# A change to a kernel

A Trainium2 kernel in Tile for eight cores. Each change is traced through the code before it is run; then its result is given, and at the end why.

## The inputs

From the reference program:

~~~python
kernel_name = 'mk_seq_postln_d1_jaxref_r4_66ff6c'
~~~

The reference program's inputs, by name, type and shape, before any split over the cores:

~~~text
L0_attn_hidden_states: bfloat16 [1, 2048, 512]
L0_attn_w_qa: bfloat16 [384, 512]
L0_attn_q_a_ln_w: bfloat16 [384]
L0_attn_w_qb: bfloat16 [3072, 384]
L0_attn_w_kva: bfloat16 [192, 512]
L0_attn_kv_a_ln_w: bfloat16 [128]
L0_attn_w_kvb: bfloat16 [4096, 128]
L0_attn_w_o: bfloat16 [512, 2048]
L0_ffn_weight: bfloat16 [512, 512]
L0_ffn_scale_weight: bfloat16 [512]
L0_ffn_bias: bfloat16 [512]
~~~

## The kernel

This version passes the check below.

~~~python
import numpy as np
import concourse.bass as bass
from concourse import mybir
from concourse.libnrt import PhysicalAddress
from concourse.replica_groups import get_dma_mask_from_physical, logical_to_physical_core_id
F32 = mybir.dt.float32
BF16 = mybir.dt.bfloat16
ACT = mybir.ActivationFunctionType
ALU = mybir.AluOpType
AX = mybir.AxisListType
GROUPS = [list(range(8))]
def input_shard_spec():
    return {}
def _tables():
    import ml_dtypes
    inv_freq = 1.0 / 10000.0 ** (np.arange(0, 64, 2, dtype=np.float32) / 64)
    t = np.arange(2048, dtype=np.float32)
    fr = np.outer(t, inv_freq.astype(np.float32)).astype(np.float32)
    cos, sin = np.cos(fr), np.sin(fr)
    ktab = np.concatenate([cos, sin], axis=1).reshape(8, 2, 128, 64).transpose(0, 2, 1, 3).reshape(8, 128, 128)
    qtab = np.zeros((8, 2, 128, 256), np.float32)
    for i in range(8):
        rows = np.arange(256) * 8 + i
        c, s = cos[rows].T, sin[rows].T
        qtab[i] = np.concatenate([c, c, c, c], axis=0), np.concatenate([s, s, s, s], axis=0)
    k = np.arange(128)[:, None]
    j = np.arange(16)[None, :]
    mask = np.stack([(k <= 8 * j + i) for i in range(8)]).astype(np.float32)
    cmn = np.eye(128).astype(ml_dtypes.bfloat16)
    rank = np.broadcast_to(np.arange(8, dtype=np.float32)[:, None, None], (8, 128, 16))
    percore = np.concatenate([ktab, mask, rank, qtab[:, 0], qtab[:, 1]], axis=2).astype(ml_dtypes.bfloat16)
    return cmn, percore
def kernel(tc, ins, outs):
    nc = tc.nc
    cmn_np, percore_np = _tables()
    cmn_d = nc.inline_tensor(cmn_np, name="cmntab")
    percore_d = nc.inline_tensor(percore_np, name="coretab")
    x = ins["L0_attn_hidden_states"]
    w_qa, w_qb = ins["L0_attn_w_qa"], ins["L0_attn_w_qb"]
    w_kva, w_kvb, w_o = ins["L0_attn_w_kva"], ins["L0_attn_w_kvb"], ins["L0_attn_w_o"]
    q_ln, kv_ln = ins["L0_attn_q_a_ln_w"], ins["L0_attn_kv_a_ln_w"]
    f_w, f_s, f_b = ins["L0_ffn_weight"], ins["L0_ffn_scale_weight"], ins["L0_ffn_bias"]
    out = outs[0]
    FULL = 4096
    LMIN, LMAX = 2.0 ** -60, 2.0 ** 60
    SCALE = 192.0 ** -0.5
    with (
        tc.tile_pool(name="cst", bufs=1) as cst,
        tc.tile_pool(name="wrk", bufs=2) as wrk,
        tc.tile_pool(name="wr1", bufs=1) as wr1,
        tc.tile_pool(name="pp", bufs=3) as pp,
        tc.psum_pool(name="psS", bufs=4) as psS,
        tc.tile_pool(name="pp1", bufs=5) as pp1,
        tc.psum_pool(name="psO", bufs=1) as psO,
        tc.psum_pool(name="psM", bufs=1) as psM,
    ):
        xkv = wr1.tile([128, 2, 512], BF16, name="Pn")
        wkva = wr1.tile([128, 2, 512], BF16, name="far")
        cmn = cst.tile([128, 128], BF16, name="cmn")
        ident = cmn[:]
        xq = cst.tile([128, 2, 512], BF16, name="xq")
        wqa = cst.tile([128, 3, 512], BF16, name="wqa")
        ctab = cst.tile([128, 672], BF16, name="ctab")
        kt = ctab[:, 0:128].rearrange("p (b d) -> p b d", b=2)
        mk, rank_col, qcos, qsin = ctab[:, 128:144], ctab[:, 144:145], ctab[:, 160:416], ctab[:, 416:672]
        kvln = cst.tile([128, 128], BF16, name="kvln")
        qln = cst.tile([128, 3], BF16, name="qln")
        wqbn = cst.tile([128, 16, 384], BF16, name="wqbn")
        wqbp = cst.tile([128, 8, 384], BF16, name="wqbp")
        wkb = cst.tile([128, 16, 128], BF16, name="wkb")
        wvl = cst.tile([128, 2, 128], BF16, name="wvl")
        wol = cst.tile([128, 4, 256], BF16, name="wol")
        fw = cst.tile([128, 4, 512], BF16, name="fw")
        fs = cst.tile([128, 4], BF16, name="fs")
        fb = cst.tile([1, 512], BF16, name="fb")
        eps6 = cst.tile([128, 1], F32, name="eps6")
        eps5 = cst.tile([128, 1], F32, name="eps5")
        ones = cst.tile([128, 128], BF16, name="ones")
        warm = cst.tile([128, 512], BF16, name="warm")
        nc.scalar.preload_act_table_set("natural_log_exp_and_others")
        nc.vector.memset(ones[:], 1.0)
        nc.vector.memset(warm[:], 0.0)
        nc.vector.memset(eps6[:], 1e-6)
        zf = cst.tile([128, 1026], BF16, name="zf")
        zfin = cst.tile([128, 8, 1026], BF16, name="zfin")
        cnt = cst.tile([1, 8], F32, name="cnt")
        nc.vector.memset(zf[:, 1024:1026], 0.0)
        nc.vector.memset(eps5[:], 1e-5)
        nc.sync.dma_start(out=wkva[:, 0, :], in_=w_kva[0:128, :])
        nc.sync.dma_start(out=wkva[0:64, 1, :], in_=w_kva[128:192, :])
        nc.gpsimd.dma_start(out=cmn[:], in_=cmn_d[:, :])
        nc.gpsimd.dma_start(out=kvln[:], in_=kv_ln[:].unsqueeze(0).partition_broadcast(128))
        nc.gpsimd.dma_start(out=qln[:], in_=q_ln[:].rearrange("(j p) -> p j", p=128))
        pid = nc.partition_id()
        xrow = x[0]
        xint = xrow.rearrange("(b p i) d -> i p b d", b=2, p=128, i=8)
        xblk = xrow.rearrange("(i b p) d -> i p b d", i=8, b=2, p=128)
        nc.sync.dma_start(out=xkv[:], in_=xblk[bass.ds(pid, 1)].squeeze(0))
        nc.sync.dma_start(out=wqa[:], in_=w_qa[:, :].rearrange("(j p) d -> p j d", p=128))
        nc.sync.dma_start(out=xq[:], in_=xint[bass.ds(pid, 1)].squeeze(0))
        nc.sync.dma_start(out=ctab[:], in_=percore_d[bass.ds(pid, 1)].squeeze(0))
        wqb3 = w_qb[:, :].rearrange("(h r) q -> r h q", r=192)
        wqbe = w_qb[:, :].rearrange("(p e r) q -> e r p q", e=2, r=192)
        wkvb3 = w_kvb[:, :].rearrange("(h r) q -> r h q", r=256)
        def load_heads(eng, lo, n):
            hs = slice(lo, lo + n)
            ps = slice(lo // 2, (lo + n) // 2)
            eng.dma_start(out=wqbn[:, hs, :], in_=wqb3[0:128, hs, :])
            eng.dma_start(out=wkb[:, hs, :], in_=wkvb3[0:128, hs, :])
            for e in range(2):
                eng.dma_start(out=wqbp[64 * e:64 * e + 64, ps, :], in_=wqbe[e, 128:192, ps, :])
        load_heads(nc.sync, 0, 4)
        load_heads(nc.sync, 4, 4)
        wt = psS.tile([128, 512], F32, name="S")
        for _ in range(9):
            nc.tensor.matmul(wt[:], lhsT=ones[:], rhs=warm[:], start=True, stop=True)
        def transpose_x(src, name):
            dst = cst.tile([128, 4, 256], BF16, name=name)
            for half in range(2):
                ps = psS.tile([128, 2, 256], BF16, name="S")
                for k in range(2):
                    for b in range(2):
                        c = 2 * half + k
                        nc.tensor.transpose(ps[:, k, b * 128:(b + 1) * 128], src[:, b, c * 128:(c + 1) * 128], ident)
                if half:
                    nc.scalar.copy(dst[:, 2:4], ps[:])
                else:
                    nc.vector.tensor_copy(dst[:, 0:2], ps[:])
            return dst
        wkvaT = cst.tile([128, 4, 192], BF16, name="wkvaT")
        ps = psO.tile([128, 4, 192], BF16, name="oA")
        for k in range(4):
            nc.tensor.transpose(ps[:, k, 0:128], wkva[:, 0, k * 128:(k + 1) * 128], ident)
            nc.tensor.transpose(ps[:, k, 128:192], wkva[0:64, 1, k * 128:(k + 1) * 128], ident[0:64, 0:64])
        nc.vector.tensor_copy(wkvaT[:], ps[:])
        xkvT = transpose_x(xkv, "xkvT")
        kv = psO.tile([128, 2, 192], F32, name="oB")
        for b in range(2):
            for k in range(4):
                nc.tensor.matmul(kv[:, b, :], lhsT=xkvT[:, k, b * 128:(b + 1) * 128], rhs=wkvaT[:, k, :],
                                 start=(k == 0), stop=(k == 3))
        ssk = wrk.tile([128, 2], F32, name="ssk")
        junk = wr1.tile([128, 128], F32, name="junk")
        for b in range(2):
            nc.scalar.activation(junk[:], kv[:, b, 0:128], ACT.Square, accum_out=ssk[:, b:b + 1])
        rk = wrk.tile([128, 2], F32, name="rk")
        nc.scalar.activation(rk[:], ssk[:], ACT.Ln, bias=eps6[:], scale=1.0 / 128)
        nc.scalar.activation(rk[:], rk[:], ACT.Exp, scale=-0.5)
        pay = cst.tile([128, 768], BF16, name="pay")
        payK = pay[:, 0:512].rearrange("p (a b k) -> p a b k", a=2, b=2)
        payV = pay[:, 512:768].rearrange("p (b v) -> p b v", b=2)
        t1 = wr1.tile([128, 2, 2, 32], F32, name="t1")
        t2 = wr1.tile([128, 2, 2, 32], F32, name="t2")
        kp = kv[:, :, 128:192].rearrange("p b (a d) -> p b a d", a=2)
        kh = wr1.tile([128, 2, 4, 32], BF16, name="kh")
        nc.vector.tensor_mul(t1[:], kp, kt[:, :, 0:32].unsqueeze(2).broadcast_to([128, 2, 2, 32]))
        nc.vector.tensor_mul(t2[:], kp, kt[:, :, 32:64].unsqueeze(2).broadcast_to([128, 2, 2, 32]))
        nc.vector.tensor_sub(kh[:, :, 0], t1[:, :, 0], t2[:, :, 1])
        nc.vector.tensor_add(kh[:, :, 1], t1[:, :, 1], t2[:, :, 0])
        nc.vector.tensor_add(kh[:, :, 2], t1[:, :, 1], t2[:, :, 0])
        nc.vector.tensor_sub(kh[:, :, 3], t2[:, :, 1], t1[:, :, 0])
        ps = psM.tile([128, 2, 128], BF16, name="m")
        for b in range(2):
            nc.tensor.transpose(ps[:, b, :], kh[:, b].rearrange("p a d -> p (a d)"), ident)
        nc.vector.tensor_copy(payK[:, 1], ps[:])
        ps = psM.tile([128, 2, 128], BF16, name="y")
        for b in range(2):
            nc.vector.scalar_tensor_tensor(payV[:, b, :], kv[:, b, 0:128], rk[:, b:b + 1], kvln[:], ALU.mult, ALU.mult)
            nc.tensor.transpose(ps[:, b, :], payV[:, b, :], ident)
        nc.vector.tensor_copy(payK[:, 0], ps[:])
        nc.gpsimd.memset(zfin[:], 0.0)
        kvall = cst.tile([128, 8, 768], BF16, name="kvall")
        with tc.collective(replica_groups=GROUPS, shared_outs=[kvall[:]], sems=1) as cc:
            (recv,) = cc.sems
            inc = cc.remote_dma_broadcast_einops(kvall[:], pay[:], remote_sem=recv, repeat="R p f -> S p R f")
            with tc.issue_after(cc.last_trigger.ins):
                load_heads(nc.gpsimd, 8, 4)
                load_heads(nc.gpsimd, 12, 4)
                nc.gpsimd.dma_start(
                    out=wvl[:],
                    in_=w_kvb[:, :].rearrange("(i h r) q -> i r h q", i=8, h=2, r=256)[bass.ds(pid, 1)].squeeze(0)[128:256],
                )
                nc.gpsimd.dma_start(
                    out=wol[:],
                    in_=w_o[:, :].rearrange("(t p) (i c) -> i p t c", p=128, i=8)[bass.ds(pid, 1)].squeeze(0),
                )
                nc.gpsimd.dma_start(out=fs[:], in_=f_s[:].rearrange("(t p) -> p t", p=128))
                nc.gpsimd.dma_start(out=fb[:], in_=f_b[:].unsqueeze(0))
                nc.gpsimd.dma_start(out=fw[:], in_=f_w[:, :].rearrange("(t p) d -> p t d", p=128))
            cc.wait_inc(recv, inc, acquire=[kvall[:]])
        wqaT = cst.tile([128, 4, 384], BF16, name="wqaT")
        for j in range(3):
            ps = psS.tile([128, 4, 128], BF16, name="S")
            for k in range(4):
                nc.tensor.transpose(ps[:, k, :], wqa[:, j, k * 128:(k + 1) * 128], ident)
            (nc.vector.tensor_copy if j == 1 else nc.scalar.copy)(wqaT[:, :, j * 128:(j + 1) * 128], ps[:])
        xqT = transpose_x(xq, "xqT")
        sq = wr1.tile([128, 3, 256], BF16, name="sq")
        ssq = psM.tile([128, 256], F32, name="m")
        cqs = []
        for j in range(3):
            cq = psS.tile([128, 256], F32, name="S")
            cqs.append(cq)
            for k in range(4):
                nc.tensor.matmul(cq[:], lhsT=wqaT[:, k, j * 128:(j + 1) * 128], rhs=xqT[:, k, :],
                                 start=(k == 0), stop=(k == 3))
            nc.scalar.activation(sq[:, j], cq[:], ACT.Square)
        for j in range(3):
            nc.tensor.matmul(ssq[:], lhsT=ones[:], rhs=sq[:, j, :], start=(j == 0), stop=(j == 2))
        rq = wr1.tile([128, 256], F32, name="rq")
        nc.scalar.activation(rq[:], ssq[:], ACT.Ln, bias=eps6[:], scale=1.0 / 384)
        nc.scalar.activation(rq[:], rq[:], ACT.Exp, scale=-0.5)
        cqn = cst.tile([128, 3, 256], BF16, name="cqn")
        for j in range(3):
            nc.vector.scalar_tensor_tensor(cqn[:, j, :], cqs[j][:], qln[:, j:j + 1], rq[:], ALU.mult, ALU.mult)
        wc = cst.tile([128, 3, 16, 128], BF16, name="wc")
        wp = cst.tile([128, 3, 8, 128], BF16, name="wp")
        qn = cst.tile([128, 16, 256], BF16, name="qn")
        qp = cst.tile([128, 8, 2, 256], BF16, name="qp")
        qpv = qp[:].rearrange("d p e q -> d (p e) q")
        turn = [0]
        def bank(shape, dt, hot):
            turn[0] += 1
            names = ("m", "y") if not hot else ("m", "S", "y", "S")
            n = names[turn[0] % len(names)]
            return (psS if n == "S" else psM).tile(shape, dt, name=n)
        def proj_wp(g, hot):
            pt = bank([128, 2, 3, 128], BF16, hot)
            for p in range(2):
                for j in range(3):
                    nc.tensor.transpose(pt[:, p, j], wqbp[:, 2 * g + p, j * 128:(j + 1) * 128], ident)
            nc.vector.tensor_copy(wp[:, :, 2 * g:2 * g + 2, :].rearrange("c j p d -> c p j d"), pt[:])
        def proj_wc(h, hot):
            ps = bank([128, 3, 128], F32, hot)
            for j in range(3):
                nc.tensor.matmul(ps[:, j, :], lhsT=wqbn[:, h, j * 128:(j + 1) * 128], rhs=wkb[:, h, :], start=True,
                                 stop=True)
            (nc.vector.tensor_copy if h % 2 else nc.scalar.copy)(wc[:, :, h, :], ps[:])
        def proj_qp(g, hot):
            pe = bank([128, 2, 256], F32, hot)
            for p in range(2):
                for j in range(3):
                    nc.tensor.matmul(pe[:, p], lhsT=wp[:, j, 2 * g + p, :], rhs=cqn[:, j, :], start=(j == 0),
                                     stop=(j == 2))
            qe = wrk.tile([128, 2, 256], BF16, name="qe")
            nc.scalar.copy(qe[:], pe[:])
            for e in range(2):
                for d, tab in ((0, qcos), (1, qsin)):
                    nc.vector.tensor_mul(qp[64 * d:64 * d + 64, 2 * g:2 * g + 2, e, :], qe[64 * e:64 * e + 64],
                                         tab[64 * e:64 * e + 64].unsqueeze(1).broadcast_to([64, 2, 256]))
        def proj_qn(h, hot):
            pq = bank([128, 2, 256], F32, hot)
            for e in range(2):
                for j in range(3):
                    nc.tensor.matmul(pq[:, e, :], lhsT=wc[:, j, h + e, :], rhs=cqn[:, j, :], start=(j == 0),
                                     stop=(j == 2))
            (nc.vector.tensor_copy if (h // 2) % 2 else nc.scalar.copy)(qn[:, h:h + 2, :], pq[:])
        for g in range(2):
            proj_wp(g, True)
            for h in range(4):
                proj_wc(4 * g + h, True)
        for g in range(2):
            proj_qp(g, True)
            proj_qn(4 * g, True)
            proj_qn(4 * g + 2, True)
        woT = wr1.tile([128, 2, 512], BF16, name="Pn")
        wovl = cst.tile([128, 2, 512], BF16, name="wovl")
        wov = cst.tile([128, 16, 512], BF16, name="wov")
        fwT = cst.tile([128, 4, 512], BF16, name="fwT")
        fws = wr1.tile([128, 4, 512], BF16, name="far")
        def wo_t(h):
            ps = bank([128, 512], BF16, False)
            for t in range(4):
                nc.tensor.transpose(ps[:, t * 128:(t + 1) * 128], wol[:, t, h * 128:(h + 1) * 128], ident)
            nc.vector.tensor_copy(woT[:, h, :], ps[:])
        def wov_mm(h):
            ps = bank([128, 512], F32, False)
            nc.tensor.matmul(ps[:], lhsT=wvl[:, h, :], rhs=woT[:, h, :], start=True, stop=True)
            nc.vector.tensor_copy(wovl[:, h, :], ps[:])
        def wov_send():
            with tc.collective(replica_groups=GROUPS, shared_outs=[wov[:]], sems=1) as cc:
                (recv,) = cc.sems
                inc = cc.remote_dma_broadcast_einops(wov[:].rearrange("p (r h) d -> p r (h d)", r=8),
                                                     wovl[:].rearrange("p h d -> p (h d)"), remote_sem=recv,
                                                     repeat="R p f -> S p R f")
                cc.wait_inc(recv, inc, acquire=[wov[:]])
        def ffn_scale(t):
            nc.vector.tensor_scalar_mul(fws[:, t, :], fw[:, t, :], fs[:, t:t + 1])
        def ffn_t(k):
            ps = bank([128, 512], BF16, False)
            for t in range(4):
                nc.tensor.transpose(ps[:, t * 128:(t + 1) * 128], fws[:, t, k * 128:(k + 1) * 128], ident)
            nc.vector.tensor_copy(fwT[:, k, :], ps[:])
        fill = []
        for g in (2, 3):
            fill.append([lambda g=g: proj_wp(g, False)])
            for h in range(0, 4, 2):
                fill.append([lambda h=4 * g + h: proj_wc(h, False), lambda h=4 * g + h + 1: proj_wc(h, False)])
            fill.append([lambda g=g: proj_qp(g, False)])
            fill.append([lambda h=4 * g: proj_qn(h, False)])
            fill.append([lambda h=4 * g + 2: proj_qn(h, False)])
        fill.append([lambda: wo_t(0), lambda: wo_t(1)])
        fill.append([lambda: wov_mm(0), lambda: wov_mm(1), wov_send])
        for t in range(4):
            fill.append([lambda t=t: ffn_scale(t)])
        for t in range(4):
            fill.append([lambda t=t: ffn_t(t)])
        acc_t, o_t, oT_t, y_t = {}, {}, {}, {}
        def emit_scores(u):
            pair, quads, kb = u
            n = len(quads)
            q0 = max(0, 16 * (kb - 8 * pair))
            qs = slice(128 * pair + q0, 128 * pair + 128)
            KT = kvall[:, kb // 2, (kb % 2) * 128:(kb % 2) * 128 + 128]
            KP = kvall[:, kb // 2, 256 + (kb % 2) * 128:256 + (kb % 2) * 128 + 128]
            Ss = [psS.tile([128, 4, 128], F32, name="S") for _ in quads]
            for S, qd in zip(Ss, quads):
                nc.tensor.matmul(S[:, :, q0:], lhsT=KT, rhs=qn[:, 4 * qd:4 * qd + 4, qs], start=True, stop=False)
            for S, qd in zip(Ss, quads):
                nc.tensor.matmul(S[:, :, q0:], lhsT=KP, rhs=qpv[:, 4 * qd:4 * qd + 4, qs], start=False, stop=True)
            P = (pp if n == 2 else pp1).tile([128, n, 4, 128], BF16, name="P%d" % n)
            for i, S in enumerate(Ss):
                nc.scalar.activation(P[:, i, :, q0:], S[:, :, q0:], ACT.Exp, scale=SCALE)
            if kb >= 8 * pair:
                Pd = P[:, :, :, q0:q0 + 16].rearrange("p g h q -> p (g h) q")
                nc.vector.tensor_mul(Pd, Pd, mk.unsqueeze(1).broadcast_to([128, 4 * n, 16]))
            return P
        def emit_pv(u, P):
            pair, quads, kb = u
            n = len(quads)
            q0 = max(0, 16 * (kb - 8 * pair))
            nkb = 8 * pair + 8
            V = kvall[:, kb // 2, 512 + (kb % 2) * 128:512 + (kb % 2) * 128 + 128]
            if kb == 0:
                acc_t[u[:2]] = wrk.tile([128, n, 4, 128], BF16, name="acc%d%d" % (n, pair))
                for qd in quads:
                    o_t[pair, qd] = psO.tile([128, 4, 128], F32, name="oB" if pair == 0 or qd == 1 else "oA")
            acc = acc_t[u[:2]]
            if kb == 0:
                nc.vector.tensor_copy(acc[:], P[:])
            else:
                nc.vector.tensor_add(acc[:, :, :, q0:], acc[:, :, :, q0:], P[:, :, :, q0:])
            for i, qd in enumerate(quads):
                nc.tensor.matmul(o_t[pair, qd][:, :, q0:], lhsT=V, rhs=P[:, i, :, q0:], start=(kb == 0),
                                 stop=(kb == nkb - 1), skip_group_check=True)
            if kb == nkb - 1:
                for i, qd in enumerate(quads):
                    finish_quad(pair, qd, acc[:, i])
        def o_proj(pair, heads, first=False, last=False, again=False):
            oT = oT_t[pair]
            if first:
                y_t[pair] = psM.tile([128, 512], F32, name="m" if again else "y")
                nc.tensor.matmul(y_t[pair][:], lhsT=ident, rhs=xq[:, pair, :], start=True, stop=False)
            for h in heads:
                nc.tensor.matmul(y_t[pair][:], lhsT=oT[:, h, :], rhs=wov[:, h, :], start=False,
                                 stop=(last and h == heads[-1]))
        def keep_warm(n):
            wt = psS.tile([128, 512], F32, name="S")
            for _ in range(n):
                nc.tensor.matmul(wt[:], lhsT=ones[:], rhs=warm[:], start=True, stop=True)
        def finish_quad(pair, qd, acc):
            if qd == 0:
                oT_t[pair] = wrk.tile([128, 16, 128], BF16, name="oT")
            oT = oT_t[pair]
            tail = pair == 1 and qd == 3
            ob = o_t[pair, qd]
            if not tail:
                ob = wrk.tile([128, 4, 128], F32, name="ob")
                (nc.vector.tensor_copy if qd % 2 else nc.scalar.copy)(ob[:], o_t[pair, qd][:])
            lp = psM.tile([128, 4, 128], F32, name="m")
            nc.tensor.matmul(lp[:], lhsT=ones[:], rhs=acc, start=True, stop=True)
            lc = wrk.tile([128, 4, 128], F32, name="lc")
            ri = wrk.tile([128, 4, 128], F32, name="ri")
            parts = (slice(0, 2), slice(2, 4)) if tail else (slice(0, 4),)
            if tail:
                keep_warm(6)
            for hs in parts:
                nc.vector.tensor_scalar(lc[:, hs], lp[:, hs], LMIN, LMAX, ALU.max, ALU.min)
            for hs in parts:
                nc.scalar.activation(ri[:, hs], lc[:, hs], ACT.Ln)
                nc.scalar.activation(ri[:, hs], ri[:, hs], ACT.Exp, scale=-1.0)
                nc.vector.tensor_mul(oT[:, 4 * qd + hs.start:4 * qd + hs.stop, :], ob[:, hs], ri[:, hs])
                if tail:
                    o_proj(pair, range(4 * qd + hs.start, 4 * qd + hs.stop), last=hs.stop == 4)
            bad = wr1.tile([1, 4, 128], F32, name="bad")
            nc.vector.scalar_tensor_tensor(bad[:], lp[0:1], 1.0, lc[0:1], ALU.mult, ALU.is_equal,
                                           accum_out=cnt[:, 4 * pair + qd:4 * pair + qd + 1])
        def exact_attention(pair, oT):
            nk = 1024 * (pair + 1)
            far = wr1.tile([128, 1024], F32, name="far")
            nc.gpsimd.iota(far[:], pattern=[[1, 1024]], base=0, channel_multiplier=-8,
                           allow_small_or_imprecise_dtypes=True)
            rank_f = wrk.tile([128, 1], F32, name="rank_f")
            nc.vector.tensor_copy(rank_f[:], rank_col)
            nc.vector.tensor_scalar(far[:], far[:], rank_f[:], -3.0e38, ALU.is_gt, ALU.mult)
            for h in range(16):
                qs = slice(128 * pair, 128 * pair + 128)
                Sx = wr1.tile([128, 2048], F32, name="Sx")
                for c in range(2 * pair + 2):
                    S = psS.tile([128, 512], F32, name="S")
                    r = 2 * c
                    nc.tensor.matmul(S[:], lhsT=qn[:, h, qs], rhs=kvall[:, r:r + 2, 0:256], start=True, stop=False)
                    nc.tensor.matmul(S[:], lhsT=qpv[:, h, qs], rhs=kvall[:, r:r + 2, 256:512], start=False, stop=True)
                    dst = Sx[:, 512 * c:512 * c + 512]
                    if c >= 2 * pair:
                        nc.vector.tensor_add(dst, S[:], far[:, 512 * (c - 2 * pair):512 * (c - 2 * pair) + 512])
                    else:
                        nc.vector.tensor_copy(dst, S[:])
                m = wrk.tile([128, 1], F32, name="mx")
                nc.vector.reduce_max(out=m[:], in_=Sx[:, 0:nk], axis=AX.X)
                nc.vector.tensor_scalar_sub(Sx[:, 0:nk], Sx[:, 0:nk], m[:])
                l = wrk.tile([128, 1], F32, name="lx")
                nc.scalar.activation(Sx[:, 0:nk], Sx[:, 0:nk], ACT.Exp, scale=SCALE, accum_out=l[:])
                nc.vector.reciprocal(l[:], l[:])
                Pn = wr1.tile([128, 2048], BF16, name="Pn")
                nc.vector.tensor_scalar_mul(Pn[:, 0:nk], Sx[:, 0:nk], l[:])
                o = psS.tile([128, 4, 128], F32, name="S")
                for c in range(nk // 512):
                    tp = psM.tile([128, 4, 128], BF16, name="m")
                    for b in range(4):
                        nc.tensor.transpose(tp[:, b, :], Pn[:, 512 * c + 128 * b:512 * c + 128 * b + 128], ident)
                    PT = wrk.tile([128, 4, 128], BF16, name="PT")
                    nc.vector.tensor_copy(PT[:], tp[:])
                    for b in range(4):
                        kb = 4 * c + b
                        nc.tensor.matmul(o[:, 0, :], lhsT=kvall[:, kb // 2, 512 + (kb % 2) * 128:640 + (kb % 2) * 128],
                                         rhs=PT[:, b, :], start=(kb == 0), stop=(kb == nk // 128 - 1))
                nc.vector.tensor_copy(oT[:, h, :], o[:, 0, :])
        def layer_norm(y, o):
            st = wrk.tile([128, 6], F32, name="bnst")
            mv = wrk.tile([128, 2], F32, name="bnmv")
            rs = wrk.tile([128, 1], F32, name="bnrs")
            nc.vector.bn_stats(st[:], y)
            nc.vector.bn_aggr(mv[:], st[:])
            nc.scalar.activation(rs[:], mv[:, 1:2], ACT.Ln, bias=eps5[:])
            nc.scalar.activation(rs[:], rs[:], ACT.Exp, scale=-0.5)
            nc.vector.tensor_scalar(o[:], y, mv[:, 0:1], rs[:], ALU.subtract, ALU.mult)
        zs = [slice(512, 1024), slice(0, 512)]
        def rest(pair, again=False, tail=False):
            zp = psS.tile([128, 512], F32, name="S") if again else psM.tile([128, 512], F32, name="m")
            nc.tensor.matmul(zp[:], lhsT=ones[0:1, :], rhs=fb[:], start=True, stop=False)
            if tail:
                keep_warm(6)
            x1 = wrk.tile([128, 512], BF16, name="x1")
            layer_norm(y_t[pair][:], x1[:])
            ps = psS.tile([128, 4, 128], BF16, name="S")
            for k in range(4):
                nc.tensor.transpose(ps[:, k, :], x1[:, k * 128:(k + 1) * 128], ident)
            x1T = wrk.tile([128, 4, 128], BF16, name="x1T")
            nc.vector.tensor_copy(x1T[:], ps[:])
            nc.tensor.matmul(zp[:], lhsT=ident, rhs=x1[:], start=False, stop=False)
            for k in range(4):
                nc.tensor.matmul(zp[:], lhsT=x1T[:, k, :], rhs=fwT[:, k, :], start=False, stop=(k == 3))
            layer_norm(zp[:], zf[:, zs[pair]])
        def deliver_first():
            zall = wr1.tile([128, 8, 512], BF16, name="Sx")
            with tc.collective(replica_groups=GROUPS, shared_outs=[zall[:]], sems=1) as cc:
                (recv,) = cc.sems
                inc = cc.remote_dma_broadcast_einops(zall[:], zf[:, zs[0]], remote_sem=recv, repeat="R p f -> S p R f")
                cc.wait_inc(recv, inc, acquire=[zall[:]])
            nc.sync.dma_start(out=outp[0], in_=zall[:])
        def deliver_last():
            good_f = wrk.tile([1, 1], F32, name="good_f")
            nc.vector.reduce_sum(out=good_f[:], in_=cnt[:], axis=AX.X)
            good = wrk.tile([1, 1], mybir.dt.int32, name="good")
            nc.vector.tensor_copy(good[:], good_f[:])
            nc.vector.tensor_single_scalar(zf[0:1, 1024:1025], good_f[:], float(FULL), op=ALU.is_equal)
            rv = nc.values_load(good[:], min_val=0, max_val=4096)
            with tc.If(rv < FULL, preferred_fallthrough_block=False):
                for pair in range(2):
                    exact_attention(pair, oT_t[pair])
                    o_proj(pair, range(16), first=True, last=True, again=True)
                    rest(pair, again=True)
            with tc.collective(replica_groups=GROUPS, shared_outs=[zfin[:]], sems=1) as cc:
                (recv,) = cc.sems
                for arm in tc.SwitchCoreId([mybir.EngineType.Pool], n=128):
                    rank = arm.logical % 8
                    root = PhysicalAddress.from_phys(logical_to_physical_core_id(arm.logical - rank))
                    if rank:
                        cc.remote_dma(zfin[:, rank, :], zf[:], remote_sem=recv, pid=root.pnc, routing_id=root.rid,
                                      dma_engine_mask=get_dma_mask_from_physical(arm.pa.phys, root.phys))
                    else:
                        cc.wait_entry_barrier(synchronizes=[zfin[:]])
                        n = 0
                        for r in range(1, 8):
                            peer = logical_to_physical_core_id(arm.logical + r)
                            n += bin(get_dma_mask_from_physical(peer, root.phys)).count("1")
                        cc.wait_inc(recv, n, acquire=[zfin[:]])
            nc.vector.tensor_copy(zfin[:, 0, :], zf[:])
            nc.sync.dma_start(out=outp[1], in_=zfin[:, :, zs[1]])
            flags_f = wrk.tile([1, 1], F32, name="flags_f")
            nc.vector.reduce_sum(out=flags_f[:], in_=zfin[0:1, :, 1024], axis=AX.X)
            flags = wrk.tile([1, 1], mybir.dt.int32, name="flags")
            nc.vector.tensor_copy(flags[:], flags_f[:])
            fv = nc.values_load(flags[:], engines=[mybir.EngineType.SP], min_val=0, max_val=8)
            with tc.If(fv < 8, preferred_fallthrough_block=False):
                nc.sync.dma_start(out=outp[0], in_=zfin[:, :, zs[0]])
        outp = out[0].rearrange("(b p i) d -> b p i d", b=2, p=128, i=8)
        units = [(1, (0, 1), kb) for kb in range(16)]
        short = [(0, (qd,), kb) for qd in range(4) for kb in range(8)]
        for kb in range(16):
            units += [(1, (2,), kb)] + short[2 * kb:2 * kb + 2]
        units += [(1, (3,), kb) for kb in range(16)]
        after = {
            (1, (3,), 1): lambda: o_proj(0, range(8), first=True),
            (1, (3,), 3): lambda: o_proj(0, range(8, 16), last=True),
            (1, (3,), 5): lambda: (rest(0), deliver_first()),
            (1, (3,), 9): lambda: o_proj(1, range(6), first=True),
            (1, (3,), 11): lambda: o_proj(1, range(6, 12)),
        }
        pending = []
        for u in units:
            pending.append((u, emit_scores(u)))
            while sum(len(v[1]) for v, _ in pending) > 2:
                emit_pv(*pending.pop(0))
            if u[1] == (0, 1) and u[2]:
                for _ in range(2 if u[2] % 2 else 1):
                    for f in (fill.pop(0) if fill else ()):
                        f()
            if u in after:
                after[u]()
        for v in pending:
            emit_pv(*v)
        rest(1, tail=True)
        deliver_last()
~~~

## The check

Each version is built for the chip and then run in the instruction-level simulator with its race detector on. The run must end, and the outputs must be finite and agree with the reference within bounds. A version can fail by a data race, a semaphore race, a deadlock, NaN or inf, wrong values, a read of memory that it has not written, or a refusal by the build. The simulator fills memory that was never written with NaN and refuses most reads of bytes that still belong to an earlier tile. Tile gives a tile its slot at its first write; tiles of one tag take their slots in the order in which the code first writes them, while other ready work may be reordered; a deadlock over slots is found when the kernel is built.

## Change 1, to the kernel above

~~~diff
--- before.py
+++ after.py
@@ -42,6 +42,7 @@
     f_w, f_s, f_b = ins["L0_ffn_weight"], ins["L0_ffn_scale_weight"], ins["L0_ffn_bias"]
     out = outs[0]
     FULL = 4096
+    NOK = 8
     LMIN, LMAX = 2.0 ** -60, 2.0 ** 60
     SCALE = 192.0 ** -0.5
     with (
@@ -81,24 +82,23 @@
         nc.vector.memset(ones[:], 1.0)
         nc.vector.memset(warm[:], 0.0)
         nc.vector.memset(eps6[:], 1e-6)
-        zf = cst.tile([128, 1026], BF16, name="zf")
-        zfin = cst.tile([128, 8, 1026], BF16, name="zfin")
+        zf = cst.tile([128, 1024], BF16, name="zf")
+        zfin = cst.tile([128, 8, 512], BF16, name="zfin")
+        fl = cst.tile([1, 2], BF16, name="fl")
+        flall = cst.tile([1, 8, 2], BF16, name="flall")
         cnt = cst.tile([1, 8], F32, name="cnt")
-        nc.vector.memset(zf[:, 1024:1026], 0.0)
+        nc.vector.memset(fl[:], 0.0)
         nc.vector.memset(eps5[:], 1e-5)
+        nc.sync.dma_start(out=cmn[:], in_=cmn_d[:, :])
         nc.sync.dma_start(out=wkva[:, 0, :], in_=w_kva[0:128, :])
         nc.sync.dma_start(out=wkva[0:64, 1, :], in_=w_kva[128:192, :])
-        nc.gpsimd.dma_start(out=cmn[:], in_=cmn_d[:, :])
         nc.gpsimd.dma_start(out=kvln[:], in_=kv_ln[:].unsqueeze(0).partition_broadcast(128))
         nc.gpsimd.dma_start(out=qln[:], in_=q_ln[:].rearrange("(j p) -> p j", p=128))
         pid = nc.partition_id()
         xrow = x[0]
         xint = xrow.rearrange("(b p i) d -> i p b d", b=2, p=128, i=8)
         xblk = xrow.rearrange("(i b p) d -> i p b d", i=8, b=2, p=128)
-        nc.sync.dma_start(out=xkv[:], in_=xblk[bass.ds(pid, 1)].squeeze(0))
-        nc.sync.dma_start(out=wqa[:], in_=w_qa[:, :].rearrange("(j p) d -> p j d", p=128))
-        nc.sync.dma_start(out=xq[:], in_=xint[bass.ds(pid, 1)].squeeze(0))
-        nc.sync.dma_start(out=ctab[:], in_=percore_d[bass.ds(pid, 1)].squeeze(0))
+        first = nc.sync.dma_start(out=xkv[:], in_=xblk[bass.ds(pid, 1)].squeeze(0))
         wqb3 = w_qb[:, :].rearrange("(h r) q -> r h q", r=192)
         wqbe = w_qb[:, :].rearrange("(p e r) q -> e r p q", e=2, r=192)
         wkvb3 = w_kvb[:, :].rearrange("(h r) q -> r h q", r=256)
@@ -109,8 +109,12 @@
             eng.dma_start(out=wkb[:, hs, :], in_=wkvb3[0:128, hs, :])
             for e in range(2):
                 eng.dma_start(out=wqbp[64 * e:64 * e + 64, ps, :], in_=wqbe[e, 128:192, ps, :])
-        load_heads(nc.sync, 0, 4)
-        load_heads(nc.sync, 4, 4)
+        with tc.issue_after(first.ins):
+            nc.sync.dma_start(out=ctab[:], in_=percore_d[bass.ds(pid, 1)].squeeze(0))
+            nc.sync.dma_start(out=wqa[:], in_=w_qa[:, :].rearrange("(j p) d -> p j d", p=128))
+            nc.sync.dma_start(out=xq[:], in_=xint[bass.ds(pid, 1)].squeeze(0))
+            load_heads(nc.sync, 0, 4)
+            load_heads(nc.sync, 4, 4)
         wt = psS.tile([128, 512], F32, name="S")
         for _ in range(9):
             nc.tensor.matmul(wt[:], lhsT=ones[:], rhs=warm[:], start=True, stop=True)
@@ -235,7 +239,7 @@
             for j in range(3):
                 nc.tensor.matmul(ps[:, j, :], lhsT=wqbn[:, h, j * 128:(j + 1) * 128], rhs=wkb[:, h, :], start=True,
                                  stop=True)
-            (nc.vector.tensor_copy if h % 2 else nc.scalar.copy)(wc[:, :, h, :], ps[:])
+            (nc.vector.tensor_copy if h % 4 == 1 or (h % 2 and not hot) else nc.scalar.copy)(wc[:, :, h, :], ps[:])
         def proj_qp(g, hot):
             pe = bank([128, 2, 256], F32, hot)
             for p in range(2):
@@ -254,7 +258,7 @@
                 for j in range(3):
                     nc.tensor.matmul(pq[:, e, :], lhsT=wc[:, j, h + e, :], rhs=cqn[:, j, :], start=(j == 0),
                                      stop=(j == 2))
-            (nc.vector.tensor_copy if (h // 2) % 2 else nc.scalar.copy)(qn[:, h:h + 2, :], pq[:])
+            (nc.vector.tensor_copy if (h // 2) % 2 and not hot else nc.scalar.copy)(qn[:, h:h + 2, :], pq[:])
         for g in range(2):
             proj_wp(g, True)
             for h in range(4):
@@ -426,7 +430,7 @@
                         nc.tensor.matmul(o[:, 0, :], lhsT=kvall[:, kb // 2, 512 + (kb % 2) * 128:640 + (kb % 2) * 128],
                                          rhs=PT[:, b, :], start=(kb == 0), stop=(kb == nk // 128 - 1))
                 nc.vector.tensor_copy(oT[:, h, :], o[:, 0, :])
-        def layer_norm(y, o):
+        def layer_norm(y, o, split=False):
             st = wrk.tile([128, 6], F32, name="bnst")
             mv = wrk.tile([128, 2], F32, name="bnmv")
             rs = wrk.tile([128, 1], F32, name="bnrs")
@@ -434,7 +438,13 @@
             nc.vector.bn_aggr(mv[:], st[:])
             nc.scalar.activation(rs[:], mv[:, 1:2], ACT.Ln, bias=eps5[:])
             nc.scalar.activation(rs[:], rs[:], ACT.Exp, scale=-0.5)
-            nc.vector.tensor_scalar(o[:], y, mv[:, 0:1], rs[:], ALU.subtract, ALU.mult)
+            if split:
+                nb = wrk.tile([128, 1], F32, name="bnnb")
+                nc.vector.scalar_tensor_tensor(nb[:], mv[:, 0:1], -1.0, rs[:], ALU.mult, ALU.mult)
+                nc.scalar.activation(o[:, 0:256], y[:, 0:256], ACT.Identity, bias=nb[:], scale=rs[:])
+                nc.vector.tensor_scalar(o[:, 256:512], y[:, 256:512], mv[:, 0:1], rs[:], ALU.subtract, ALU.mult)
+            else:
+                nc.vector.tensor_scalar(o, y, mv[:, 0:1], rs[:], ALU.subtract, ALU.mult)
         zs = [slice(512, 1024), slice(0, 512)]
         def rest(pair, again=False, tail=False):
             zp = psS.tile([128, 512], F32, name="S") if again else psM.tile([128, 512], F32, name="m")
@@ -442,8 +452,8 @@
             if tail:
                 keep_warm(6)
             x1 = wrk.tile([128, 512], BF16, name="x1")
-            layer_norm(y_t[pair][:], x1[:])
-            ps = psS.tile([128, 4, 128], BF16, name="S")
+            layer_norm(y_t[pair][:], x1[:], tail)
+            ps = psM.tile([128, 4, 128], BF16, name="y")
             for k in range(4):
                 nc.tensor.transpose(ps[:, k, :], x1[:, k * 128:(k + 1) * 128], ident)
             x1T = wrk.tile([128, 4, 128], BF16, name="x1T")
@@ -451,7 +461,7 @@
             nc.tensor.matmul(zp[:], lhsT=ident, rhs=x1[:], start=False, stop=False)
             for k in range(4):
                 nc.tensor.matmul(zp[:], lhsT=x1T[:, k, :], rhs=fwT[:, k, :], start=False, stop=(k == 3))
-            layer_norm(zp[:], zf[:, zs[pair]])
+            layer_norm(zp[:], zf[:, zs[pair]], tail)
         def deliver_first():
             zall = wr1.tile([128, 8, 512], BF16, name="Sx")
             with tc.collective(replica_groups=GROUPS, shared_outs=[zall[:]], sems=1) as cc:
@@ -459,42 +469,53 @@
                 inc = cc.remote_dma_broadcast_einops(zall[:], zf[:, zs[0]], remote_sem=recv, repeat="R p f -> S p R f")
                 cc.wait_inc(recv, inc, acquire=[zall[:]])
             nc.sync.dma_start(out=outp[0], in_=zall[:])
-        def deliver_last():
+        def share_flags():
             good_f = wrk.tile([1, 1], F32, name="good_f")
             nc.vector.reduce_sum(out=good_f[:], in_=cnt[:], axis=AX.X)
-            good = wrk.tile([1, 1], mybir.dt.int32, name="good")
-            nc.vector.tensor_copy(good[:], good_f[:])
-            nc.vector.tensor_single_scalar(zf[0:1, 1024:1025], good_f[:], float(FULL), op=ALU.is_equal)
-            rv = nc.values_load(good[:], min_val=0, max_val=4096)
-            with tc.If(rv < FULL, preferred_fallthrough_block=False):
+            nc.vector.tensor_single_scalar(fl[:, 0:1], good_f[:], float(FULL), op=ALU.is_equal)
+            with tc.collective(replica_groups=GROUPS, shared_outs=[flall[:]], sems=1) as cc:
+                (recv,) = cc.sems
+                inc = cc.remote_dma_broadcast_einops(flall[:], fl[:], remote_sem=recv, repeat="R p f -> S p R f")
+                cc.wait_inc(recv, inc, acquire=[flall[:]])
+            h4 = wrk.tile([1, 4, 2], F32, name="h4")
+            nc.gpsimd.tensor_add(h4[:], flall[:, 0:4], flall[:, 4:8])
+            h2 = wrk.tile([1, 2, 2], F32, name="h2")
+            nc.gpsimd.tensor_add(h2[:], h4[:, 0:2], h4[:, 2:4])
+            h1 = wrk.tile([1, 2], F32, name="h1")
+            nc.gpsimd.tensor_add(h1[:], h2[:, 0], h2[:, 1])
+            good = wrk.tile([1, 2], mybir.dt.int32, name="good")
+            nc.gpsimd.tensor_copy(good[:], h1[:])
+            return good
+        def deliver_last(good):
+            rv = nc.values_load(good[0:1, 0:1], min_val=0, max_val=8)
+            with tc.If(rv < NOK, preferred_fallthrough_block=False):
                 for pair in range(2):
                     exact_attention(pair, oT_t[pair])
                     o_proj(pair, range(16), first=True, last=True, again=True)
                     rest(pair, again=True)
-            with tc.collective(replica_groups=GROUPS, shared_outs=[zfin[:]], sems=1) as cc:
-                (recv,) = cc.sems
+                deliver_first()
+            with tc.collective(replica_groups=GROUPS, shared_outs=[zfin[:]], sems=2) as cc:
                 for arm in tc.SwitchCoreId([mybir.EngineType.Pool], n=128):
                     rank = arm.logical % 8
                     root = PhysicalAddress.from_phys(logical_to_physical_core_id(arm.logical - rank))
                     if rank:
-                        cc.remote_dma(zfin[:, rank, :], zf[:], remote_sem=recv, pid=root.pnc, routing_id=root.rid,
-                                      dma_engine_mask=get_dma_mask_from_physical(arm.pa.phys, root.phys))
+                        for ps, sem in zip(halves, cc.sems):
+                            cc.remote_dma(zfin[ps, rank, :], zf[ps, zs[1]], remote_sem=sem, pid=root.pnc,
+                                          routing_id=root.rid,
+                                          dma_engine_mask=get_dma_mask_from_physical(arm.pa.phys, root.phys))
                     else:
                         cc.wait_entry_barrier(synchronizes=[zfin[:]])
                         n = 0
                         for r in range(1, 8):
                             peer = logical_to_physical_core_id(arm.logical + r)
                             n += bin(get_dma_mask_from_physical(peer, root.phys)).count("1")
-                        cc.wait_inc(recv, n, acquire=[zfin[:]])
-            nc.vector.tensor_copy(zfin[:, 0, :], zf[:])
-            nc.sync.dma_start(out=outp[1], in_=zfin[:, :, zs[1]])
-            flags_f = wrk.tile([1, 1], F32, name="flags_f")
-            nc.vector.reduce_sum(out=flags_f[:], in_=zfin[0:1, :, 1024], axis=AX.X)
-            flags = wrk.tile([1, 1], mybir.dt.int32, name="flags")
-            nc.vector.tensor_copy(flags[:], flags_f[:])
-            fv = nc.values_load(flags[:], engines=[mybir.EngineType.SP], min_val=0, max_val=8)
-            with tc.If(fv < 8, preferred_fallthrough_block=False):
-                nc.sync.dma_start(out=outp[0], in_=zfin[:, :, zs[0]])
+                        for ps, sem in zip(halves, cc.sems):
+                            cc.wait_inc(sem, n, acquire=[zfin[ps]])
+            for ps in halves:
+                nc.vector.tensor_copy(zfin[ps, 0, :], zf[ps, zs[1]])
+            for ps in halves:
+                nc.sync.dma_start(out=outp[1][ps], in_=zfin[ps])
+        halves = (slice(0, 64), slice(64, 128))
         outp = out[0].rearrange("(b p i) d -> b p i d", b=2, p=128, i=8)
         units = [(1, (0, 1), kb) for kb in range(16)]
         short = [(0, (qd,), kb) for qd in range(4) for kb in range(8)]
@@ -521,5 +542,6 @@
                 after[u]()
         for v in pending:
             emit_pv(*v)
+        good = share_flags()
         rest(1, tail=True)
-        deliver_last()
+        deliver_last(good)
~~~

### Trace

1. Hunks in order.
   - `NOK = 8` is added.
   - `zf` goes to [128,1024] and `zfin` to [128,8,512]. `fl` [1,2] and `flall` [1,8,2] are new.
   - The `cmn` load moves to SP. The `ctab`, `wqa`, `xq` and head loads move under `tc.issue_after(first.ins)`.
   - Copy engines change in `proj_wc` and `proj_qn`.
   - `layer_norm` gains `split`, with tag "bnnb".
   - The transposes in `rest` move from tag "S" to psM tag "y".
   - `share_flags` is a new collective with Pool adds in h4, h2 and h1, and a Pool copy into `good`.
   - `deliver_last` branches on `rv < NOK`, calls `deliver_first()` inside the If, and sends two 64-partition halves on two semaphores. The final SP If is removed.

2. Space. `zfin` was 8*1026*2 = 16416 bytes per partition and is now 8192. `zf` drops from 2052 to 2048. The new tiles are tens of bytes each, so the total shrinks. PSUM tags are still S (4), oA, oB, m, y: 8 banks. Nothing grows.

3. Loads. Does any moved load lose its ordering against a reader? Every reader depends on its tile's write, and Tile makes that wait from the tile access. `issue_after` adds only NoSync edges from later SP DMAs to `first`, which is traced earlier. `first` itself depends on nothing inside the block, so there is no cycle. `cmn` is an ordinary same-dtype copy, legal on SP. The `first=` parameter of `o_proj` is local and does not disturb the name.

4. Copy engines. With hot and h = 0..3, only h%4 == 1 goes to VectorE; with hot false, all odd h do. ScalarE reads fp32 PSUM and writes bf16 SBUF, which is legal. Hot `proj_qn` always uses ScalarE. Values and regions are unchanged.

5. Split layer norm. `nb` = mean*(-1)*rs, so Identity(y*rs + nb) = (y-mean)*rs, matching the VectorE half. `nb[:]` is written in full before ScalarE reads it. Columns 0:256 and 256:512 cover the 512 outputs. Identity is among the cheap fillers, and the Trainium skill says such functions appear in every table set.

6. Could the two halves collide? `y_t[1]` is [128,512] F32, exactly one 2 KiB bank, and both engines read it. The Trainium skill says even two reads by different engines of one bank and quadrant collide. Here both reads are of one tile, and Tile's bank tracking serializes any same-bank pair of engines within a tensor. The split gains less time than intended, but the accesses are ordered.

7. Tag "y" in `rest`. Could `ps = psM.tile(..., name="y")` wait for ever on `y_t[pair]`? For pair 0, `o_proj(0, ...)` finishes at (1,(3,),3). `rest(0)` runs at kb 5: `layer_norm(y_t[pair][:], ...)` holds the last reads of `y_t[0]`, and only then is `ps` written. `ps` is freed by the `x1T` copy. At kb 9 `o_proj(1, range(6), first=True)` takes "y" again. For pair 1, `finish_quad` writes the last matmul, the layer norm reads, then `ps` is written. First-write order is y_t[0], ps, y_t[1], ps, with each release ahead of the next write.

8. Does other work take "y" in between? `fill` holds 12+2+4+4 = 22 entries. Units kb = 1..15 with quads (0,1) pop 8*2+7 = 23 times, so `bank()` is done before phase two. In the fallback, `again=True` puts `y_t` in "m", `zp` in "S" and `ps` in "y". No cycle appears there: `tp` in "m" is released before the next "m".

9. Flags. `cnt` columns 4*pair+qd run over 0..7, all written by `finish_quad`. The last one comes in the final `emit_pv` loop, before `share_flags()`. Eight sums of 512 give 4096, so `fl[:, 0:1]` is 1.0, and `fl[:,1]` is 0 from the memset. Both elements are therefore written before the broadcast reads `fl`. `flall` has no memset. Is it read unwritten? The broadcast form is that of `kvall`, which also has none: each rank fills its [1,2] slot and `cc.wait_inc(recv, inc, acquire=[flall[:]])` gates the reads. `inc` comes from the call, so no hand count can be wrong for the small shape.

10. Pool adds. `flall[:, 0:4] + flall[:, 4:8]` has shape [1,4,2]; then [1,2,2]; then h2[:,0] + h2[:,1] is [1,2]. All are in SBUF on partition 0, with no PSUM. Consecutive Pool instructions are dependent, but partition 0 belongs to one core and Tile tracks the dependence. The outputs are F32, so 8.0 becomes int 8 exactly. `good[0:1, 0:1]` lies within min 0, max 8.

11. Collective inside the If. Could one core enter and another skip? `rv` is now the sum over all eight flags, identical on every core, so all run `deliver_first` or none do. This is what makes dropping the final SP If sound: `outp[0]` is rewritten inside the branch. `zall` shares tag "Sx" with `Sx`, whose last read in each pass precedes the send. How the builder treats a collective in an If is not printed. If flags are good, the branch is skipped: 8 < 8 is false.

12. Removed waits. The flag column no longer travels in `zf`, and `flags_f`, `flags` and `fv` are gone. Nothing else reads `zf[:,1024]` or `zfin[0:1,:,1024]`. The second `outp[0]` store is ordered after the first as an output dependence.

13. Last collective. Ranks 1..7 each send 64 partitions on sem 0 and 64 on sem 1, each with the same mask. The root's `n` sums the popcounts of seven masks, and each semaphore gets one DMA per rank, so each is due `n`, as one was before. The semaphores are separate, so one half's completions cannot fill the other's wait. `zfin[ps, rank, :]` and `zf[ps, zs[1]]` are both [64,512].

14. Is `zfin` fully written at the output? `nc.gpsimd.memset(zfin[:], 0.0)` remains, the entry barrier names `zfin[:]`, and the two acquires cover partitions 0..63 and 64..127. Slot 0 is copied per half. `outp[1][ps]` is [64,8,512], matching `zfin[ps]`. `halves` is bound before `deliver_last` is called.

15. Could `share_flags` block progress? Its Pool wait needs only peers' flags, each produced before `rest(1)`. `rest(1)` uses PE, ScalarE and VectorE, so none of it queues behind that Pool wait.

16. Weighing. No fault follows from the printed lines. The riskiest new access is the ScalarE/VectorE split of one PSUM bank, closed by same-bank serialization within the `y_t` and `zp` tiles. Residual doubt lies with the collective in the If and the tiny [1,2] broadcast, whose builder rules are not printed. The version is expected to pass.

Verdict before the run: it passes the check (chance of passing: 77 in 100).

### Result

The version passed the check.

## Why change 1 passed

A near version was refused by the build:

~~~text
AssertionError: tensor_tensor on nc.gpsimd: an integer add needs in0, in1 and out of one dtype, got dt.float32, dt.float32 and dt.int32 (neuron-cc: NCC_EBIR028 "Integer TensorTensor operation add requires matching dtypes for all operands"); convert first, or use nc.vector.tensor_tensor
~~~

From that version to this one:

~~~diff
--- before.py
+++ after.py
@@ -482,6 +482,8 @@
             h2 = wrk.tile([1, 2, 2], F32, name="h2")
             nc.gpsimd.tensor_add(h2[:], h4[:, 0:2], h4[:, 2:4])
+            h1 = wrk.tile([1, 2], F32, name="h1")
+            nc.gpsimd.tensor_add(h1[:], h2[:, 0], h2[:, 1])
             good = wrk.tile([1, 2], mybir.dt.int32, name="good")
-            nc.gpsimd.tensor_add(good[:], h2[:, 0], h2[:, 1])
+            nc.gpsimd.tensor_copy(good[:], h1[:])
             return good
         def deliver_last(good):
~~~

The near version broke at the end of `share_flags`, where eight BF16 flags must become an int32 that `nc.values_load(good[0:1, 0:1], ...)` reads.

The near version made the last Pool add do the conversion: `nc.gpsimd.tensor_add(good[:], h2[:, 0], h2[:, 1])`, with two F32 inputs and an int32 output. The build refused it. The message states the deciding rule: an integer add on `nc.gpsimd` needs in0, in1 and out of one dtype, and it got float32, float32, int32. Of the three Pool adds only the one into `good` has that triple, so it is the add refused. The Trainium skill's GPSIMD page fits it: the exact integer add is the case where inputs and output are all one 32-bit integer dtype.

This version adds into `h1`, which is F32 like `h2`, and converts separately with `nc.gpsimd.tensor_copy(good[:], h1[:])`. The earlier adds, BF16 flags into F32 `h4` and F32 into F32 `h2`, have no integer output and were not named by the message. The first kernel never met the rule: it reduced `cnt` on VectorE into F32 `good_f` and copied that into int32 `good`.

Numerically the conversion is exact, since the sum of flags is a whole number between 0 and 8. The simulator's pass says nothing of a run on the chip (not run).

The trace in hindsight. Step 10 reached the deciding place by going through the adds and noting "The outputs are F32, so 8.0 becomes int 8 exactly", but it used the dtype for exactness only and never named the dtype rule that refuses an int32 output of F32 inputs. Recounted: 22 fill entries against 23 pops, 8 times 512 gives 4096, and `zfin` goes from 16416 to 8192 bytes. Steps 11 and 16 left open the collective inside the If and the [1,2] broadcast, both resting on unprinted builder rules; the result settles that the build takes both, while whether the fallback arm computes rightly is not shown.

To carry over. When a sum moves to the Pool engine and ends in an integer, check the dtypes of each add: for example, give the add a float output and convert with a separate copy, because an integer output with float inputs is refused.
